# Embedding, gated linear recurrence and routed expert FFN with low-rank chunk

A Trainium2 kernel in raw Bass, and a series of changes to it. Each change is traced through the code, then its result is given.

The kernel handles 2048 tokens as four blocks of 512, each held as four 128-row tiles in `hidden`. The pool engine gathers text rows and image latents, the tensor engine projects the latents and computes gate, router, expert and down products as split high and low float32r matmuls, the scalar engine evaluates tanh, exp and sqrt, and the vector engine does normalisation, the scan and the products with PSUM. PSUM is used as four `ring` banks, two `turn` banks for transposes and two `rows` banks for 128-row outputs. Block 0 is started by a prologue; then a `Fori` of two trips runs `gates` for block i + 1 next to the experts and `down` of block i, and a tail finishes the last blocks. Counting semaphores, most with one increment per tile, bank or chunk, order all engines.

## The inputs

The reference program's inputs, by name, type and shape:

~~~text
x: int32 [2, 1024]
L0_tok_tok_emb: float32 [8000, 512]
L0_tok_codebook: float32 [4096, 64]
L0_tok_proj_w: float32 [512, 64]
L0_attn_W_in: float32 [1024, 512]
L0_attn_a_param: float32 [128]
L0_ffn_G: float32 [512, 8]
L0_ffn_gate_w: float32 [8, 64, 512]
L0_ffn_up_w: float32 [8, 64, 512]
L0_ffn_down_w: float32 [8, 512, 64]
L0_ffn_lora_A: float32 [8, 16, 512]
L0_ffn_lora_B: float32 [8, 512, 16]
~~~

## The kernel

This version passes the check below. Parts that the changes do not touch are left out, as marked.

~~~python
from contextlib import ExitStack
import concourse.bass as bass
from concourse import mybir
F32 = mybir.dt.float32
F32R = mybir.dt.float32r
I32 = mybir.dt.int32
ALU = mybir.AluOpType
ACT = mybir.ActivationFunctionType
X = mybir.AxisListType.X
P = 128
T = 2048
SEQ = 1024
D = 512
BT = 512
NB = T // BT
TT = BT // P
KC = D // P
E = 8
F = 64
R = 16
Q = 64
VOCAB = 8000
VQ = 4096
EPS = 1e-5
GC = KC + 1
LORA = KC
ORDER = (0, 1, 2, LORA, 3)
FW = 4096 + 512 + GC * D
PIECE = 1024
OUT_OF_RANGE = 1 << 20
ROUTE = 21
def tower_program(nc, ids, tok_emb, codebook, proj, w_in, a_param, router, w_ffn,
                  identity, selector, rank, out):
    ctx = ExitStack()
    with ctx:
        def sb(name, shape, dt=F32):
            return ctx.enter_context(nc.sbuf_tensor(name, shape, dt))
        def sem(name):
            return ctx.enter_context(nc.semaphore(name))
# ... lines 40 to 86 left out
        ring = [ctx.enter_context(nc.psum_tensor(f"ring{n}", [P, BT], F32)) for n in range(4)]
        turn = [ctx.enter_context(nc.psum_tensor(f"turn{n}", [P, D], F32)) for n in range(2)]
        rows = [ctx.enter_context(nc.psum_tensor(f"rows{n}", [P, D], F32)) for n in range(2)]
# ... lines 90 to 154 left out
        win_lo_pool = sem("win_lo_pool")
        ffn_lo_pool = sem("ffn_lo_pool")
        latents_split = sem("latents_split")
        x1_ready = sem("x1_ready")
        rstd1_ready = sem("rstd1_ready")
        rstd2_ready = sem("rstd2_ready")
        prod_lo_ready = sem("prod_lo_ready")
        GU, LA, DN = 0, 4096, 4096 + 512
        SCALE_A, SCALE_A2 = 10, 11
        WIN_DVE = 4
        FFN_DVE = 5
        ROWS_IN = 16 * TT
        def piece(n):
            return slice(n * PIECE, (n + 1) * PIECE)
        win_stage = [decay[:, 0:2, :], decay[:, 2:4, :], mix[:, 0:2, :], mix[:, 2:4, :]]
        ffn_stage = [chan[:, 2:4, :], prod[:, 0:2, :]]
        ffn_stage += [hidden[:, t:t + 2, :] for t in range(2 * TT, 4 * TT, 2)]
        ffn_stage += [prod[:, 0:2, :]]
        ffn_stage = [s.rearrange("p c t -> p (c t)") for s in ffn_stage]
        def x1_buffers(b):
            return (x2_hi, x2_lo) if isinstance(b, int) and b == 0 else (xg_hi, xg_lo)
        def win_raw(m):
            return (decay, mix)[m // 4][:, m % 4, :]
        def win_part(w, m):
            return w[:, m, :, :].rearrange("p k f -> p (k f)")
        def gu(w, c, g, k):
            at = GU + ((2 * c + g) * KC + k) * P
            return w[:, at:at + P]
        def register_wait_ends(eng):
            eng.sem_inc(wait_carrier, 1)
        block = ctx.enter_context(nc.Block())
        @block.sync
        def _(sp):
            sp.dma_start(ids_sb[:, :], ids).then_inc(ids_in, 16)
            for n, there in enumerate((None, latents_in_0[0], text_in_0[0], text_in_0[0])):
                if there is not None:
                    sp.wait_ge(there, ROWS_IN // 2)
                sp.dma_start(win_stage[n].rearrange("p c t -> p (c t)"),
                             w_in[:, piece(n)]).then_inc(win_in[n], 16)
                if n == 0:
                    sp.dma_start(router_raw[:, :, :], router).then_inc(small_in, 16)
                    sp.dma_start(select_raw, selector).then_inc(small_in, 16)
                    sp.dma_start(rank_sb[:, :, :], rank).then_inc(small_in, 16)
            sp.wait_ge(text_in_0[1], ROWS_IN // 2)
            for n in range(FW // PIECE):
                if n == 6:
                    sp.wait_ge(ffn_lo_dve, 2)
                sp.dma_start(ffn_stage[n], w_ffn[:, piece(n)]).then_inc(ffn_in[n], 16)
            with sp.Fori(0, T // P) as t:
                sp.wait_ge(finished, t + 1)
                sp.dma_start(out[t], hidden[:, t, :]).then_inc(stored, 16)
            sp.wait_ge(stored, 16 * (T // P))
        @block.tensor
        def _(pe):
            def split_product(acc, w_hi, w_lo, x_hi, x_lo, first, last):
                pe.matmul(acc, w_hi, x_hi, start=first, stop=False)
                pe.matmul(acc, w_hi, x_lo, start=False, stop=False)
                return pe.matmul(acc, w_lo, x_hi, start=False, stop=last)
            def turn_latents(b):
                pe.wait_ge(latents_split, 2 * (b + 2))
                for j in range(TT):
                    mm = pe.transpose(turn[1][:, j * P:(j + 1) * P],
                                      latent_parts[:, j, :].bitcast(F32), ident[:, :])
                mm.then_inc(latents_turned, 1)
            def project(b, j):
                pe.wait_ge(latent_T_ready, j // 2 + 1 if isinstance(b, int) and b == 0 else b + 2)
                for t in (j, j + 1):
                    if t >= 2:
                        pe.wait_ge(embedded, TT * b + t - 1)
                    lhs = latent_T[:, t * P:(t + 1) * P]
                    pe.matmul(rows[t % 2][:, :], lhs, proj_hi[:, :], start=True, stop=False)
                    pe.matmul(rows[t % 2][:, :], lhs, proj_lo[:, :], start=False, stop=True)\
                        .then_inc(proj_done, 1)
            def turn_normed(b, j, bank, normed_sem, done):
                pe.wait_ge(normed_sem, TT * b + j + 1)
                for c in range(KC):
                    mm = pe.transpose(turn[bank][:, c * P:(c + 1) * P],
                                      normed[:, j % 2, c * P:(c + 1) * P], ident[:, :])
                mm.then_inc(done, 1)
            def turn_1(b, j):
                if j >= 2:
                    pe.wait_ge(x1_lo_ready, TT * b + j - 1)
                turn_normed(b, j, j % 2, normed1, x1_turned)
            def turn_2(b, j, after_latents):
                if j == 0:
                    pe.wait_ge(mixed, TT * (b + 1))
                elif j == 1 and after_latents:
                    pe.wait_ge(latent_T_ready, b + 4)
                elif j >= 2:
                    pe.wait_ge(x2_lo_ready, TT * b + j - 1)
                turn_normed(b, j, j % 2, normed2, x2_turned)
            def turn_back(b, j):
                for t in (j, j + 1):
                    if t == 0:
                        pe.wait_ge(scanned, KC * (b + 1))
                    elif t >= 2:
                        pe.wait_ge(mixed, TT * b + t - 1)
                    for c in range(KC):
                        mm = pe.transpose(turn[(t + 1) % 2][:, c * P:(c + 1) * P],
                                          chan[:, c, t * P:(t + 1) * P], ident[:, :])
                    mm.then_inc(scan_turned, 1)
            def gate(b, m):
                x_hi, x_lo = x1_buffers(b)
                acc = ring[m % 4][:, :]
                if isinstance(b, int) and b == 0:
                    pe.wait_ge(win_hi_ready, m + 1)
                    if m < WIN_DVE:
                        pe.wait_ge(win_lo_dve, m + 1)
                    else:
                        pe.wait_ge(win_lo_pool, m - WIN_DVE + 1)
                if m >= 4:
                    pe.wait_ge(tanh_done, 2 * KC * b + m - 3)
                if m == 0:
                    pe.wait_ge(x1_hi_ready, TT * (b + 1))
                for k in range(KC):
                    pe.matmul(acc, win_hi[:, m, k, :], x_hi[:, k, :], start=(k == 0), stop=False)
                    pe.matmul(acc, win_lo[:, m, k, :], x_hi[:, k, :], start=False, stop=False)
                if m == 0:
                    pe.wait_ge(x1_lo_ready, TT * (b + 1))
                for k in range(KC):
                    mm = pe.matmul(acc, win_hi[:, m, k, :], x_lo[:, k, :],
                                   start=False, stop=(k == KC - 1))
                mm.then_inc(gate_done, 1)
            def gates(b, embed_next):
                gate(b, 0)
                gate(b, 1)
                gate(b, 2)
                turn_back(b - 1, 0)
                gate(b, 3)
                turn_back(b - 1, 2)
                gate(b, 4)
                if embed_next:
                    pe.wait_ge(mixed, TT * b - 1)
                    turn_latents(b + 1)
                gate(b, 5)
                turn_2(b - 1, 0, embed_next)
                turn_2(b - 1, 1, embed_next)
                gate(b, 6)
                turn_2(b - 1, 2, embed_next)
                turn_2(b - 1, 3, embed_next)
                if embed_next:
                    project(b + 1, 0)
                gate(b, 7)
                if embed_next:
                    project(b + 1, 2)
            def expert(b, c, g, bank):
                for k in range(KC):
                    mm = split_product(ring[bank][:, :], gu(ffn_hi, c, g, k), gu(ffn_lo, c, g, k),
                                       x2_hi[:, k, :], x2_lo[:, k, :], k == 0, k == KC - 1)
                mm.then_inc(expert_done, 1)
            def spread(bank, c):
                pe.matmul(ring[bank][:, :], select[:, c, :], weights_T,
                          start=True, stop=True).then_inc(spread_done, 1)
            def router_logits(b, after_gates):
                if after_gates:
                    pe.wait_ge(tanh_done, 2 * KC * (b + 1) + 5)
                pe.wait_ge(x2_hi_ready, TT * (b + 1))
                for k in range(KC):
                    pe.matmul(ring[0][:, :], router_w[:, k * 2 * E:k * 2 * E + P], x2_hi[:, k, :],
                              start=(k == 0), stop=False)
                pe.wait_ge(x2_lo_ready, TT * (b + 1))
                for k in range(KC):
                    mm = pe.matmul(ring[0][:, :], router_w[:, k * 2 * E:k * 2 * E + P],
                                   x2_lo[:, k, :], start=False, stop=(k == KC - 1))
                mm.then_inc(logits_done, 1)
            def experts(b, after_gates):
                def gate_read(m):
                    if after_gates:
                        pe.wait_ge(tanh_done, 2 * KC * (b + 1) + m + 1)
                gate_read(5)
                expert(b, 0, 0, 1)
                pe.wait_ge(logits_copied, b + 1)
                register_wait_ends(pe)
                for j in range(TT):
                    mm = pe.transpose(turn[0][:, j * 2 * E:(j + 1) * 2 * E],
                                      logits_T[:, j * P:(j + 1) * P], ident[0:2 * E, 0:2 * E])
                mm.then_inc(logits_turned, 1)
                gate_read(6)
                expert(b, 0, 1, 2)
                gate_read(7)
                expert(b, 1, 0, 3)
                expert(b, 1, 1, 0)
                pe.wait_ge(routed, ROUTE * (b + 1))
                register_wait_ends(pe)
                for j in range(TT):
                    mm = pe.transpose(turn[1][0:2 * E, j * P:(j + 1) * P],
                                      route_w[:, j, :].bitcast(F32), ident[:, :])
                mm.then_inc(weights_turned, 1)
                pe.wait_ge(gate_used, KC * b + 1)
                expert(b, 2, 0, 1)
                pe.wait_ge(weights_T_ready, b + 1)
                pe.wait_ge(up_used, KC * b + 1)
                spread(2, 0)
                pe.wait_ge(gate_used, KC * b + 2)
                expert(b, 2, 1, 3)
                pe.wait_ge(up_used, KC * b + 2)
                spread(0, 1)
                pe.wait_ge(weighted, GC * b + 1)
                expert(b, 3, 0, 2)
                pe.wait_ge(gate_used, KC * b + 3)
                expert(b, 3, 1, 1)
                pe.wait_ge(up_used, KC * b + 3)
                spread(3, 2)
                pe.wait_ge(weighted, GC * b + 2)
                for k in range(KC):
                    la = slice(LA + k * P, LA + (k + 1) * P)
                    mm = split_product(ring[0][:, :], ffn_hi[:, la], ffn_lo[:, la],
                                       x2_hi[:, k, :], x2_lo[:, k, :], k == 0, k == KC - 1)
                mm.then_inc(lora_done, 1)
                pe.wait_ge(gate_used, KC * b + 4)
                spread(2, LORA)
                pe.wait_ge(up_used, KC * b + 4)
                spread(1, 3)
            def down_part(b, j, first, last):
                for n in range(first, last):
                    c = ORDER[n]
                    if j == 0:
                        pe.wait_ge(prod_lo_ready, GC * b + n + 1)
                    dn = slice(DN + c * D, DN + (c + 1) * D)
                    mm = split_product(rows[j % 2][:, :], xg_hi[:, c, j * P:(j + 1) * P],
                                       xg_lo[:, c, j * P:(j + 1) * P],
                                       ffn_hi[:, dn], ffn_lo[:, dn], n == 0, n == GC - 1)
                if last == GC:
                    mm.then_inc(down_done, 1)
            def down(b, turn_1_next, turn_last):
                for j in (0, 1):
                    if turn_1_next:
                        pe.wait_ge(embedded, TT * (b + 2) + j + 3)
                    down_part(b, j, 0, GC - 1)
                    if turn_last:
                        turn_back(b + 1, 2 * j)
                for j in (0, 1):
                    down_part(b, j, GC - 1, GC)
                if turn_1_next:
                    turn_1(b + 2, 0)
                    turn_1(b + 2, 1)
                if turn_last:
                    turn_2(b + 1, 0, False)
                    turn_2(b + 1, 1, False)
                pe.wait_ge(finished, TT * b + 1)
                down_part(b, 2, 0, GC)
                if turn_1_next:
                    turn_1(b + 2, 2)
                if turn_last:
                    turn_2(b + 1, 2, False)
                    turn_2(b + 1, 3, False)
                pe.wait_ge(finished, TT * b + 2)
                down_part(b, 3, 0, GC)
                if turn_1_next:
                    turn_1(b + 2, 3)
            pe.wait_ge(ident_in, 16)
            for h in range(2):
                pe.wait_ge(latents_split, 2 * (h + 1))
                for j in (2 * h, 2 * h + 1):
                    mm = pe.transpose(turn[h][:, j * P:(j + 1) * P],
                                      latent_parts[:, j, :].bitcast(F32), ident[:, :])
                mm.then_inc(latents_turned, 1)
                if h == 0:
                    pe.wait_ge(proj_hi_ready, 1)
                    pe.wait_ge(small_lo_ready, 1)
                project(0, 2 * h)
            for j in range(TT):
                turn_1(0, j)
            gate(0, 0)
            turn_latents(1)
            gate(0, 1)
            project(1, 0)
            gate(0, 2)
            project(1, 2)
            gate(0, 3)
            gate(0, 4)
            turn_1(1, 0)
# ... lines 427 to 431 left out
            gate(0, 7)
            pe.wait_ge(ffn_hi_ready, FW // PIECE)
            pe.wait_ge(ffn_lo_dve, FFN_DVE)
            pe.wait_ge(ffn_lo_pool, FW // PIECE - FFN_DVE)
            pe.wait_ge(small_lo_ready, 2)
            pe.wait_ge(select_ready, 1)
            with pe.Fori(0, NB - 2) as i:
                gates(i + 1, True)
                router_logits(i, True)
                experts(i, True)
                down(i, True, False)
            gates(NB - 1, False)
            router_logits(NB - 2, True)
            experts(NB - 2, True)
            down(NB - 2, False, True)
            router_logits(NB - 1, False)
            experts(NB - 1, False)
            down(NB - 1, False, False)
        @block.scalar
        def _(act):
            def high_x(b, j, bank, turned, x_hi, ready):
                act.wait_ge(turned, TT * b + j + 1)
                act.activation(x_hi[:, 0:KC, j * P:(j + 1) * P],
                               turn[bank][:, :].rearrange("p (c t) -> p c t", c=KC),
                               ACT.Copy).then_inc(ready, 1)
            def high_1(b, j):
                high_x(b, j, j % 2, x1_turned, x1_buffers(b)[0], x1_hi_ready)
            def high_2(b, j):
                high_x(b, j, j % 2, x2_turned, x2_hi, x2_hi_ready)
            def copy_latents(b):
                act.wait_ge(latents_turned, b + 2)
                act.activation(latent_T[:, :], turn[1][:, :], ACT.Copy).then_inc(latent_T_ready, 1)
            def copy_latents_0(h):
                act.wait_ge(latents_turned, h + 1)
                half = slice(h * BT // 2, (h + 1) * BT // 2)
                act.activation(latent_T[:, half], turn[h][:, half], ACT.Copy)\
                    .then_inc(latent_T_ready, 1)
            def gate_tanh(b, m):
                if not (isinstance(b, int) and b == 0):
                    act.wait_ge(scanned, KC * (b - 1) + m // 2 + 1)
                act.wait_ge(gate_done, 2 * KC * b + m + 1)
                act.activation((decay if m % 2 else mix)[:, m // 2, :], ring[m % 4][:, :],
                               ACT.Tanh, scale=0.5).then_inc(tanh_done, 1)
            def decays(b, c):
                act.wait_ge(tanh_done, 2 * KC * b + 2 * c + 2)
                act.wait_ge(gated, KC * b + c + 1)
                act.activation(mix[:, c, :], decay[:, c, :], ACT.Exp,
                               bias=ap_sb[:, SCALE_A2:SCALE_A2 + 1],
                               scale=ap_sb[:, SCALE_A2:SCALE_A2 + 1]).then_inc(exp_done, 1)
                act.activation(decay[:, c, :], decay[:, c, :], ACT.Exp,
                               bias=ap_sb[:, SCALE_A:SCALE_A + 1],
                               scale=ap_sb[:, SCALE_A:SCALE_A + 1]).then_inc(exp_done, 1)
            def roots(b):
                for c in range(KC):
                    act.wait_ge(clamped, KC * b + c + 1)
                    act.activation(mix[:, c, :], mix[:, c, :], ACT.Sqrt, bias=quarter[:, 0:1],
                                   scale=-0.25).then_inc(mix_ready, 1)
            def gates(b, embed_next):
                for m in range(4):
                    gate_tanh(b, m)
                decays(b, 0)
                gate_tanh(b, 4)
                if embed_next:
                    copy_latents(b + 1)
                gate_tanh(b, 5)
                high_2(b - 1, 0)
                high_2(b - 1, 1)
                decays(b, 1)
                gate_tanh(b, 6)
                high_2(b - 1, 2)
                high_2(b - 1, 3)
                gate_tanh(b, 7)
                decays(b, 2)
            def silu(b, c):
                act.wait_ge(expert_done, 2 * KC * b + 2 * c + 1)
                if c == 3:
                    act.wait_ge(prod_lo_ready, GC * b + 1)
                act.activation(prod[:, c % 3, :], ring[(1, 3, 1, 2)[c]][:, :],
                               ACT.Tanh, scale=0.5).then_inc(silu_tanh, 1)
            def high_prod(b, n):
                c = ORDER[n]
                act.wait_ge(weighted, GC * b + n + 1)
                act.activation(xg_hi[:, c, :], prod[:, c % 3, :], ACT.Copy)\
                    .then_inc(prod_hi_ready, 1)
            def experts(b, recur_next):
                act.wait_ge(logits_done, b + 1)
                act.activation(logits_T, ring[0][0:2 * E, :], ACT.Copy)\
                    .then_inc(logits_copied, 1)
                if recur_next:
                    decays(b + 1, KC - 1)
                silu(b, 0)
                act.wait_ge(routed, ROUTE * b + 3)
                act.activation(route[:, 1, :, :], route[:, 0, :, :], ACT.Exp)\
                    .then_inc(route_exp, 1)
                silu(b, 1)
                act.wait_ge(weights_turned, b + 1)
                act.activation(weights_T, turn[1][0:2 * E, :], ACT.Copy)\
                    .then_inc(weights_T_ready, 1)
                silu(b, 2)
                high_prod(b, 0)
                if recur_next:
                    roots(b + 1)
                high_prod(b, 1)
                silu(b, 3)
                high_prod(b, 2)
                act.wait_ge(lora_done, b + 1)
                act.wait_ge(prod_lo_ready, GC * b + 2)
                act.activation(prod[:, LORA % 3, :], ring[0][:, :], ACT.Copy)\
                    .then_inc(lora_copied, 1)
                high_prod(b, 3)
                high_prod(b, 4)
            def high_win(m):
                act.wait_ge(win_in[m // 2], 16)
                act.activation(win_part(win_hi, m), win_raw(m), ACT.Copy)\
                    .then_inc(win_hi_ready, 1)
            def high_ffn(n):
                act.wait_ge(ffn_in[n], 16)
                act.activation(ffn_hi[:, piece(n)], ffn_stage[n], ACT.Copy)\
                    .then_inc(ffn_hi_ready, 1)
            act.dma_start(ap_sb[:, 0:1], a_param).then_inc(a_in, 16)
            act.dma_start(proj_raw, proj).then_inc(proj_in, 16)
            act.dma_start(ident[:, :], identity).then_inc(ident_in, 16)
            act.wait_ge(soft_dve, 2)
            act.activation(ap_sb[:, 3:4], ap_sb[:, 2:3], ACT.Exp).then_inc(soft_act, 1)
            act.wait_ge(soft_dve, 3)
            act.activation(ap_sb[:, 5:6], ap_sb[:, 4:5], ACT.Ln).then_inc(soft_act, 1)
            act.wait_ge(proj_in, 16)
            act.activation(proj_hi[:, :], proj_raw, ACT.Copy).then_inc(proj_hi_ready, 1)
            high_win(0)
            high_win(1)
            copy_latents_0(0)
            copy_latents_0(1)
            act.wait_ge(small_in, 16 * 3)
            act.wait_ge(pool_set, 4)
            act.activation(router_hi_lo[:, :, 0:E], router_raw[:, :, :], ACT.Copy)\
                .then_inc(router_hi_ready, 1)
            act.activation(select[:, :, :].rearrange("p c r -> p (c r)"), select_raw, ACT.Copy)\
                .then_inc(select_ready, 1)
            high_win(2)
            high_win(3)
            high_1(0, 0)
            high_1(0, 1)
            for m in range(4, 2 * KC):
                high_win(m)
            high_1(0, 2)
            high_1(0, 3)
            for n in range(4):
                high_ffn(n)
            act.wait_ge(soft_dve, 13)
            act.wait_ge(win_lo_dve, WIN_DVE)
            act.wait_ge(win_lo_pool, 2 * KC - WIN_DVE)
            gate_tanh(0, 0)
            copy_latents(1)
# ... lines 585 to 614 left out
        def _(dve):
            def statistics(b, j, stats, moments, added, done):
                for t in (j, j + 1):
                    dve.wait_ge(added, TT * b + t + 1)
                    register_wait_ends(dve)
                    dve.bn_stats(stats[:, t, :], hidden[:, TT * b + t, :]).then_inc(done, 1)
                for t in (j, j + 1):
                    dve.wait_ge(done, 2 * (TT * b + j) + 1 + t - j)
                    register_wait_ends(dve)
                    dve.bn_aggr(moments[:, t, :], stats[:, t, :]).then_inc(done, 1)
            def embed(b, j):
                if isinstance(b, int) and b == 0:
                    dve.wait_ge(text_in_0[j // 2], ROWS_IN // 2)
                elif j == 0:
                    dve.wait_ge(text_in, ROWS_IN * b)
                for t in (j, j + 1):
                    dve.wait_ge(proj_done, TT * b + t + 1)
                    dve.tensor_tensor(hidden[:, TT * b + t, :], hidden[:, TT * b + t, :],
                                      rows[t % 2][:, :], ALU.add).then_inc(embedded, 1)
                statistics(b, j, stats1, moments1, embedded, stats1_done)
# ... lines 635 to 640 left out
            def normalise(b, j, moments, rstd, done):
                dve.tensor_scalar(normed[:, j % 2, :], hidden[:, TT * b + j, :],
                                  moments[:, j, 0:1], rstd[:, j, :], ALU.subtract, ALU.mult)\
                    .then_inc(done, 1)
# ... lines 645 to 651 left out
            def norm_1(b, j):
                first = isinstance(b, int) and b == 0
                if first and j in (0, 2):
                    dve.wait_ge(rstd1_ready, j + 2)
                elif j == 0:
                    dve.wait_ge(rstd1_ready, 2 * (b + 2))
                if j >= 2:
                    dve.wait_ge(x1_turned, TT * b + j - 1)
                normalise(b, j, moments1, rstd1, normed1)
            def low_1(b, j):
                low_x(b, j, j % 2, *x1_buffers(b), x1_hi_ready, x1_lo_ready)
# ... lines 663 to 668 left out
            def low_2(b, j):
                low_x(b, j, j % 2, x2_hi, x2_lo, x2_hi_ready, x2_lo_ready)
# ... lines 671 to 675 left out
            def clamp(b, c):
                dve.wait_ge(exp_done, 2 * (KC * b + c) + 1)
                dve.tensor_scalar(mix[:, c, :], mix[:, c, :], 1.0, None, ALU.min)\
                    .then_inc(clamped, 1)
            def recur(b, c):
                dve.wait_ge(mix_ready, KC * b + c + 1)
                dve.tensor_tensor(chan[:, c, :], chan[:, c, :], mix[:, c, :], ALU.mult)\
                    .then_inc(b_ready, 1)
                dve.wait_ge(b_ready, KC * b + c + 1)
                if c == 0:
                    dve.wait_ge(carried, b + 1)
                dve.tensor_tensor_scan(chan[:, c, :], decay[:, c, :], chan[:, c, :],
                                       initial=carry[:, c, :], op0=ALU.mult, op1=ALU.add)\
                    .then_inc(scanned, 1)
                if c == KC - 1:
                    dve.wait_ge(scanned, KC * (b + 1))
                    dve.tensor_tensor(carry[:, :, :], chan[:, :, BT - 1:BT],
                                      keep[:, b, :].unsqueeze(2), ALU.mult).then_inc(carried, 1)
# ... lines 694 to 698 left out
                def over(n):
                    return route1[:, n, :, :].to_broadcast([P, *wide])
# ... lines 701 to 748 left out
            def silu_up(b, c):
                gate_bank, up_bank = ((1, 2), (3, 0), (1, 3), (2, 1))[c]
                slot = prod[:, c % 3, :]
                dve.wait_ge(silu_tanh, KC * b + c + 1)
                dve.scalar_tensor_tensor(slot, slot, 1.0, ring[gate_bank][:, :],
                                         ALU.add, ALU.mult).then_inc(gate_used, 1)
                dve.wait_ge(gate_used, KC * b + c + 1)
                dve.wait_ge(expert_done, 2 * KC * b + 2 * c + 2)
                dve.tensor_tensor(slot, slot, ring[up_bank][:, :], ALU.mult).then_inc(up_used, 1)
            def weigh(b, n):
                c = ORDER[n]
                slot = prod[:, c % 3, :]
                if c == LORA:
                    dve.wait_ge(lora_copied, b + 1)
                else:
                    dve.wait_ge(up_used, KC * b + c + 1)
                dve.wait_ge(spread_done, GC * b + n + 1)
                dve.tensor_tensor(slot, slot, ring[(2, 0, 3, 2, 1)[n]][:, :], ALU.mult)\
                    .then_inc(weighted, 1)
            def finish(b, j):
                dve.wait_ge(down_done, TT * b + j + 1)
                dve.tensor_tensor(hidden[:, TT * b + j, :], hidden[:, TT * b + j, :],
                                  rows[j % 2][:, :], ALU.add).then_inc(finished, 1)
            def low_win(m):
                dve.wait_ge(win_hi_ready, m + 1)
                dve.tensor_tensor(win_part(win_lo, m), win_raw(m),
                                  win_part(win_hi, m).bitcast(F32), ALU.subtract)\
                    .then_inc(win_lo_dve, 1)
            def low_ffn(n):
                dve.wait_ge(ffn_hi_ready, n + 1)
                dve.tensor_tensor(ffn_lo[:, piece(n)], ffn_stage[n],
                                  ffn_hi[:, piece(n)].bitcast(F32), ALU.subtract)\
                    .then_inc(ffn_lo_dve, 1)
            dve.memset(hidden[:, 0:TT, :], 0.0).then_inc(zeroed, 1)
            dve.wait_ge(ids_in, 16)
            dve.tensor_scalar(idx_tmp[:, 0, :], ids_sb[:, :], 0.0, float(OUT_OF_RANGE),
# ... lines 785 to 791 left out
                .then_inc(idx_step, 1)
            dve.tensor_tensor(text_idx[:, :], ids_sb[:, :], idx_tmp[:, 0, :], ALU.max)\
                .then_inc(idx_step, 1)
            dve.wait_ge(a_in, 16)
            def col(n):
                return ap_sb[:, n:n + 1]
            dve.tensor_scalar(col(1), col(0), -1.0, None, ALU.mult).then_inc(soft_dve, 1)
            dve.wait_ge(soft_dve, 1)
            dve.tensor_tensor(col(2), col(0), col(1), ALU.min).then_inc(soft_dve, 1)
            dve.memset(hidden[:, TT:2 * TT, :], 0.0).then_inc(zeroed, 1)
            dve.wait_ge(soft_act, 1)
            dve.tensor_scalar(col(4), col(3), 1.0, None, ALU.add).then_inc(soft_dve, 1)
            dve.wait_ge(soft_dve, 3)
            dve.tensor_scalar(col(6), col(4), 1.0, None, ALU.subtract).then_inc(soft_dve, 1)
            dve.wait_ge(soft_dve, 4)
            dve.tensor_scalar(col(7), col(6), 0.0, None, ALU.is_equal).then_inc(soft_dve, 1)
            dve.wait_ge(soft_dve, 5)
            dve.tensor_tensor(col(6), col(6), col(7), ALU.add).then_inc(soft_dve, 1)
            dve.wait_ge(soft_act, 2)
# ... lines 811 to 820 left out
            dve.wait_ge(soft_dve, 11)
            dve.tensor_scalar(col(SCALE_A), col(9), -4.0, None, ALU.mult).then_inc(soft_dve, 1)
            dve.tensor_scalar(col(SCALE_A2), col(9), -8.0, None, ALU.mult).then_inc(soft_dve, 1)
            dve.wait_ge(proj_hi_ready, 1)
            dve.tensor_tensor(proj_lo[:, :], proj_raw, proj_hi[:, :].bitcast(F32), ALU.subtract)\
                .then_inc(small_lo_ready, 1)
            def split_latents_0(h):
                at, raw = slice(2 * h, 2 * h + 2), latents[:, 0, 2 * h:2 * h + 2, :]
                dve.wait_ge(latents_in_0[h], ROWS_IN // 2)
                dve.tensor_copy(latent_parts[:, at, 0:Q], raw).then_inc(latents_split, 1)
                dve.wait_ge(latents_split, 2 * h + 1)
                dve.tensor_tensor(latent_parts[:, at, Q:2 * Q], raw,
                                  latent_parts[:, at, 0:Q].bitcast(F32), ALU.subtract)\
                    .then_inc(latents_split, 1)
            split_latents_0(0)
            low_win(0)
            split_latents_0(1)
            embed(0, 0)
            embed(0, 2)
            dve.wait_ge(select_ready, 1)
            norm_1(0, 0)
            norm_1(0, 1)
            norm_1(0, 2)
            low_1(0, 0)
            norm_1(0, 3)
            low_1(0, 1)
            low_1(0, 2)
            low_1(0, 3)
            for m in range(1, WIN_DVE):
                low_win(m)
            dve.wait_ge(router_hi_ready, 1)
            dve.tensor_tensor(router_hi_lo[:, :, E:2 * E], router_raw[:, :, :],
                              router_hi_lo[:, :, 0:E].bitcast(F32), ALU.subtract)\
                .then_inc(small_lo_ready, 1)
            dve.memset(keep[:, :, :], 1.0).then_inc(zeroed, 1)
            dve.wait_ge(zeroed, 3)
            for b in range(NB):
                if (b + 1) * BT % SEQ == 0:
                    dve.memset(keep[:, b, :], 0.0).then_inc(zeroed, 1)
            dve.memset(carry[:, :, :], 0.0).then_inc(carried, 1)
            for n in range(4):
# ... lines 862 to 881 left out
            for c in range(KC):
                recur(0, c)
            def gates(b, embed_next):
                mix_in(b - 1, 0)
                mix_in(b - 1, 2)
                gate_x(b, 0)
                norm_2(b - 1, 0)
                norm_2(b - 1, 1)
                gate_x(b, 1)
                norm_2(b - 1, 2)
                low_2(b - 1, 0)
                norm_2(b - 1, 3)
                low_2(b - 1, 1)
                gate_x(b, 2)
                low_2(b - 1, 2)
                low_2(b - 1, 3)
                if embed_next:
                    embed(b + 1, 0)
                gate_x(b, 3)
                for c in range(KC - 1):
                    clamp(b, c)
                if embed_next:
                    embed(b + 1, 2)
            def experts(b, recur_next):
                route_steps(b, 1, 3)
                if recur_next:
                    clamp(b + 1, KC - 1)
                silu_up(b, 0)
                route_steps(b, 4, ROUTE)
                silu_up(b, 1)
                weigh(b, 0)
                silu_up(b, 2)
                weigh(b, 1)
                if recur_next:
                    recur(b + 1, 0)
                    recur(b + 1, 1)
                silu_up(b, 3)
                weigh(b, 2)
                if recur_next:
                    recur(b + 1, 2)
                weigh(b, 3)
                weigh(b, 4)
                if recur_next:
                    recur(b + 1, 3)
            with dve.Fori(0, NB - 2) as i:
                gates(i + 1, True)
                experts(i, True)
                norm_1(i + 2, 0)
                norm_1(i + 2, 1)
                finish(i, 0)
                finish(i, 1)
                norm_1(i + 2, 2)
                low_1(i + 2, 0)
# ... lines 935 to 960 left out
        def _(pool):
            def gather(b, idx, table, rows_of, dst, done, tiles=range(TT)):
                if b > 1:
                    pool.wait_ge(done, ROWS_IN * (b - 1))
                for j in tiles:
                    t = TT * b + j
                    pool.indirect_dma_start(
                        out=dst(j), out_offset=None, in_=table,
                        in_offset=bass.IndirectOffsetOnAxis(ap=idx[:, t:t + 1], axis=0),
                        bounds_check=rows_of - 1, oob_is_err=False).then_inc(done, 16)
            def gather_text(b, done=text_in, tiles=range(TT)):
                gather(b, text_idx, tok_emb, VOCAB, lambda j: hidden[:, TT * b + j, :], done, tiles)
            def gather_latents(b, done=latents_in, tiles=range(TT)):
                gather(b, image_idx, codebook, VQ, lambda j: latents[:, b % 2, j, :], done, tiles)
            def split_latents(b, slot):
                pool.wait_ge(latents_in, ROWS_IN * b)
                pool.wait_ge(latents_turned, b + 1)
                register_wait_ends(pool)
                raw = latents[:, slot, :, :]
                pool.tensor_copy(latent_parts[:, :, 0:Q], raw).then_inc(latents_split, 1)
                pool.wait_ge(latents_split, 2 * b + 3)
                register_wait_ends(pool)
                pool.tensor_tensor(latent_parts[:, :, Q:2 * Q], raw,
                                   latent_parts[:, :, 0:Q].bitcast(F32), ALU.subtract)\
                    .then_inc(latents_split, 1)
            def inverse_std(b, moments, rstd, stats_done, done, count, first=0, last=TT):
                pool.wait_ge(stats_done, 2 * (TT * b + last))
                register_wait_ends(pool)
                pool.tensor_scalar(rstd[:, first:last, :], moments[:, first:last, 1:2], EPS, None,
                                   ALU.add).then_inc(done, 1)
                pool.wait_ge(done, count + 1)
                pool.tensor_tensor(rstd[:, first:last, :], rstd[:, first:last, :],
                                   minus_half[:, first:last, :], ALU.pow).then_inc(done, 1)
            def whole_x(b, c):
                x_hi, x_lo = x1_buffers(b)
                if c == 0:
                    pool.wait_ge(x1_lo_ready, TT * (b + 1))
                    if not (isinstance(b, int) and b == 0):
                        pool.wait_ge(scan_turned, TT * b)
                pool.tensor_tensor(chan[:, c, :], x_hi[:, c, :].bitcast(F32),
                                   x_lo[:, c, :].bitcast(F32), ALU.add).then_inc(x1_ready, 1)
            def gates(b):
                whole_x(b, 0)
                whole_x(b, 1)
                inverse_std(b - 1, moments2, rstd2, stats2_done, rstd2_ready, 2 * (b - 1))
                whole_x(b, 2)
                whole_x(b, 3)
            def experts(b, embed_next):
                if embed_next:
                    inverse_std(b + 2, moments1, rstd1, stats1_done, rstd1_ready, 2 * (b + 3))
                for n, c in enumerate(ORDER):
                    pool.wait_ge(prod_hi_ready, GC * b + n + 1)
                    pool.tensor_tensor(xg_lo[:, c, :], prod[:, c % 3, :],
                                       xg_hi[:, c, :].bitcast(F32), ALU.subtract)\
                        .then_inc(prod_lo_ready, 1)
            def low_win(m):
                pool.wait_ge(win_hi_ready, m + 1)
                pool.tensor_tensor(win_part(win_lo, m), win_raw(m),
                                   win_part(win_hi, m).bitcast(F32), ALU.subtract)\
                    .then_inc(win_lo_pool, 1)
# ... lines 1021 to 1028 left out
            pool.memset(router_w[:, :].bitcast(F32), 0.0).then_inc(pool_set, 1)
            pool.wait_ge(pool_set, 1)
            pool.wait_ge(idx_step, 4)
            for h in range(2):
                half = (2 * h, 2 * h + 1)
                gather_latents(0, latents_in_0[h], half)
                pool.wait_ge(zeroed, 1)
                pool.wait_ge(idx_step, 5)
                gather_text(0, text_in_0[h], half)
            gather_latents(1)
            pool.wait_ge(pool_set, 3)
            inverse_std(0, moments1, rstd1, stats1_done, rstd1_ready, 0, 0, 2)
            inverse_std(0, moments1, rstd1, stats1_done, rstd1_ready, 2, 2, 4)
            split_latents(1, 1)
            for m in range(WIN_DVE, 2 * KC):
                low_win(m)
            pool.wait_ge(zeroed, 2)
            gather_text(1)
            pool.wait_ge(latents_split, 6)
            pool.memset(latents[:, :, :, :], 0.0).then_inc(pool_set, 1)
            pool.wait_ge(small_lo_ready, 1)
            whole_x(0, 0)
# ... lines 1051 to 1061 left out
            pool.wait_ge(ffn_lo_pool, FW // PIECE - FFN_DVE)
            pool.memset(hidden[:, 2 * TT:4 * TT, :], 0.0).then_inc(pool_set, 1)
            pool.wait_ge(pool_set, 6)
            gather_text(2)
# ... lines 1066 to 1074 left out
def kernel(x, L0_tok_tok_emb, L0_tok_codebook, L0_tok_proj_w, L0_attn_W_in, L0_attn_a_param,
# ... lines 1076 to 1079 left out
    def chunks(w):
        return np.asarray(w).reshape(-1, P, KC, P).transpose(3, 0, 2, 1)
# ... lines 1082 to 1109 left out
    for name, a in arrays.items():
        arrays[name] = a = np.ascontiguousarray(a)
        args[name] = nc.dram_tensor(name, a.shape, mybir.dt.from_np(a.dtype),
                                    kind="ExternalInput").ap()
    out = nc.dram_tensor("out", (T // P, P, D), F32, kind="ExternalOutput").ap()
# ... lines 1115 to 1118 left out
~~~

## The check

Each version is built for the chip and then run in the instruction-level simulator with its race detector on. The run must end, and the outputs must be finite and agree with the reference within bounds. A version can fail by a data race (a PSUM bank conflict among them), a semaphore race, a deadlock, NaN or inf, wrong values, a read of memory that it has not written, or a refusal by the build. The simulator fills memory that was never written with NaN and refuses most reads of bytes that still belong to an earlier tile.

## Change 1, to the kernel above

~~~diff
--- before.py
+++ after.py
@@ -210,6 +210,9 @@
                 pe.matmul(acc, w_hi, x_hi, start=first, stop=False)
                 pe.matmul(acc, w_hi, x_lo, start=False, stop=False)
                 return pe.matmul(acc, w_lo, x_hi, start=False, stop=last)
+            def keep_warm(n):
+                for _ in range(n):
+                    pe.transpose(ring[3][:, 0:P], ident[:, :], ident[:, :])
             def turn_latents(b):
                 pe.wait_ge(latents_split, 2 * (b + 2))
                 for j in range(TT):
@@ -255,7 +258,6 @@
                     mm.then_inc(scan_turned, 1)
             def gate(b, m):
                 x_hi, x_lo = x1_buffers(b)
-                acc = ring[m % 4][:, :]
                 if isinstance(b, int) and b == 0:
                     pe.wait_ge(win_hi_ready, m + 1)
                     if m < WIN_DVE:
@@ -264,39 +266,36 @@
                         pe.wait_ge(win_lo_pool, m - WIN_DVE + 1)
                 if m >= 4:
                     pe.wait_ge(tanh_done, 2 * KC * b + m - 3)
-                if m == 0:
-                    pe.wait_ge(x1_hi_ready, TT * (b + 1))
-                for k in range(KC):
-                    pe.matmul(acc, win_hi[:, m, k, :], x_hi[:, k, :], start=(k == 0), stop=False)
-                    pe.matmul(acc, win_lo[:, m, k, :], x_hi[:, k, :], start=False, stop=False)
-                if m == 0:
-                    pe.wait_ge(x1_lo_ready, TT * (b + 1))
-                for k in range(KC):
-                    mm = pe.matmul(acc, win_hi[:, m, k, :], x_lo[:, k, :],
-                                   start=False, stop=(k == KC - 1))
+                elif not (isinstance(b, int) and b == 0):
+                    pe.wait_ge(tanh_done, 2 * KC * (b - 1) + m + 5)
+                parts = 1 if m else 2
+                for h in range(parts):
+                    if m == 0:
+                        pe.wait_ge(x1_lo_ready, TT * b + (h + 1) * TT // 2)
+                    at = slice(h * BT // parts, (h + 1) * BT // parts)
+                    for k in range(KC):
+                        mm = split_product(ring[m % 4][:, at], win_hi[:, m, k, :],
+                                           win_lo[:, m, k, :], x_hi[:, k, at], x_lo[:, k, at],
+                                           k == 0, k == KC - 1)
                 mm.then_inc(gate_done, 1)
             def gates(b, embed_next):
-                gate(b, 0)
-                gate(b, 1)
-                gate(b, 2)
+                for m in range(4):
+                    gate(b, m)
                 turn_back(b - 1, 0)
-                gate(b, 3)
+                gate(b, 4)
                 turn_back(b - 1, 2)
-                gate(b, 4)
+                gate(b, 5)
                 if embed_next:
                     pe.wait_ge(mixed, TT * b - 1)
                     turn_latents(b + 1)
-                gate(b, 5)
+                gate(b, 6)
                 turn_2(b - 1, 0, embed_next)
                 turn_2(b - 1, 1, embed_next)
-                gate(b, 6)
+                gate(b, 7)
                 turn_2(b - 1, 2, embed_next)
                 turn_2(b - 1, 3, embed_next)
                 if embed_next:
                     project(b + 1, 0)
-                gate(b, 7)
-                if embed_next:
-                    project(b + 1, 2)
             def expert(b, c, g, bank):
                 for k in range(KC):
                     mm = split_product(ring[bank][:, :], gu(ffn_hi, c, g, k), gu(ffn_lo, c, g, k),
@@ -384,7 +383,7 @@
                     if turn_last:
                         turn_back(b + 1, 2 * j)
                 for j in (0, 1):
-                    down_part(b, j, GC - 1, GC)
+                    down_part(b, j, 3, GC)
                 if turn_1_next:
                     turn_1(b + 2, 0)
                     turn_1(b + 2, 1)
@@ -413,8 +412,13 @@
                     pe.wait_ge(proj_hi_ready, 1)
                     pe.wait_ge(small_lo_ready, 1)
                 project(0, 2 * h)
-            for j in range(TT):
-                turn_1(0, j)
+            keep_warm(24)
+            turn_1(0, 0)
+            turn_1(0, 1)
+            keep_warm(4)
+            turn_1(0, 2)
+            turn_1(0, 3)
+            keep_warm(8)
             gate(0, 0)
             turn_latents(1)
             gate(0, 1)
@@ -438,6 +442,7 @@
             with pe.Fori(0, NB - 2) as i:
                 gates(i + 1, True)
                 router_logits(i, True)
+                project(i + 2, 2)
                 experts(i, True)
                 down(i, True, False)
             gates(NB - 1, False)
@@ -489,18 +494,18 @@
             def gates(b, embed_next):
                 for m in range(4):
                     gate_tanh(b, m)
+                gate_tanh(b, 4)
                 decays(b, 0)
-                gate_tanh(b, 4)
+                gate_tanh(b, 5)
                 if embed_next:
                     copy_latents(b + 1)
-                gate_tanh(b, 5)
+                decays(b, 1)
+                gate_tanh(b, 6)
                 high_2(b - 1, 0)
                 high_2(b - 1, 1)
-                decays(b, 1)
-                gate_tanh(b, 6)
+                gate_tanh(b, 7)
                 high_2(b - 1, 2)
                 high_2(b - 1, 3)
-                gate_tanh(b, 7)
                 decays(b, 2)
             def silu(b, c):
                 act.wait_ge(expert_done, 2 * KC * b + 2 * c + 1)
@@ -913,16 +918,14 @@
                 silu_up(b, 2)
                 weigh(b, 1)
                 if recur_next:
-                    recur(b + 1, 0)
-                    recur(b + 1, 1)
+                    for c in range(3):
+                        recur(b + 1, c)
                 silu_up(b, 3)
                 weigh(b, 2)
                 if recur_next:
-                    recur(b + 1, 2)
+                    recur(b + 1, 3)
                 weigh(b, 3)
                 weigh(b, 4)
-                if recur_next:
-                    recur(b + 1, 3)
             with dve.Fori(0, NB - 2) as i:
                 gates(i + 1, True)
                 experts(i, True)
~~~

The change reorders tensor- and scalar-engine gates and vector-engine recur, splits gate 0 into halves, adds keep_warm calls, moves the second project call behind router_logits, and alters a down_part range. Two things are to be checked: whether gate writes a ring bank only after gate_tanh has read it, and whether down adds each n exactly once into rows[0] and rows[1].

In the scalar engine's `gates`, `gate_tanh(b, m)` runs for m = 0 to 7 in order, and tanh m of block b brings `tanh_done` to 8b + m + 1. `gate` writes `ring[m % 4]`. For m >= 4 it waits for 8b + m - 3, the read by tanh m - 4. For m < 4 and b > 0 the new line waits for 8(b - 1) + m + 5, the read by tanh m + 4 of the block before. The `keep_warm` calls write `ring[3]` before `gate(0, 0)`. The first place holds.

In `down`, tiles j = 0 and 1 take `down_part(b, j, 0, GC - 1)`, n = 0, 1, 2, 3, then `down_part(b, j, 3, GC)`, n = 3, 4. Only n == 0 starts a group, and nothing else writes `rows[j % 2]` between the two calls. The Trainium skill's PSUM page says that a matmul without the start flag adds where the bit is set. `ORDER[3]` is `LORA`, so that product enters twice. `finish` adds the bank to `hidden`, and two tiles of every four carry a doubled low-rank term.

Verdict: it gives wrong values.

Result: the version gave wrong values.

~~~text
output 0 (2, 1024, 512): relative error 5.192e-01 (under 2e-2 is asked for); farthest at (1, 629, 470): -22.715408325195312 for -10.529215812683105
~~~

## Change 2, to the kernel above

~~~diff
--- before.py
+++ after.py
@@ -210,6 +210,9 @@
                 pe.matmul(acc, w_hi, x_hi, start=first, stop=False)
                 pe.matmul(acc, w_hi, x_lo, start=False, stop=False)
                 return pe.matmul(acc, w_lo, x_hi, start=False, stop=last)
+            def keep_warm(n):
+                for _ in range(n):
+                    pe.transpose(ring[3][:, 0:P], ident[:, :], ident[:, :])
             def turn_latents(b):
                 pe.wait_ge(latents_split, 2 * (b + 2))
                 for j in range(TT):
@@ -255,7 +258,6 @@
                     mm.then_inc(scan_turned, 1)
             def gate(b, m):
                 x_hi, x_lo = x1_buffers(b)
-                acc = ring[m % 4][:, :]
                 if isinstance(b, int) and b == 0:
                     pe.wait_ge(win_hi_ready, m + 1)
                     if m < WIN_DVE:
@@ -264,32 +266,32 @@
                         pe.wait_ge(win_lo_pool, m - WIN_DVE + 1)
                 if m >= 4:
                     pe.wait_ge(tanh_done, 2 * KC * b + m - 3)
-                if m == 0:
-                    pe.wait_ge(x1_hi_ready, TT * (b + 1))
-                for k in range(KC):
-                    pe.matmul(acc, win_hi[:, m, k, :], x_hi[:, k, :], start=(k == 0), stop=False)
-                    pe.matmul(acc, win_lo[:, m, k, :], x_hi[:, k, :], start=False, stop=False)
-                if m == 0:
-                    pe.wait_ge(x1_lo_ready, TT * (b + 1))
-                for k in range(KC):
-                    mm = pe.matmul(acc, win_hi[:, m, k, :], x_lo[:, k, :],
-                                   start=False, stop=(k == KC - 1))
+                elif not (isinstance(b, int) and b == 0):
+                    pe.wait_ge(tanh_done, 2 * KC * (b - 1) + m + 5)
+                parts = 1 if m else 2
+                for h in range(parts):
+                    if m == 0:
+                        pe.wait_ge(x1_lo_ready, TT * b + (h + 1) * TT // 2)
+                    at = slice(h * BT // parts, (h + 1) * BT // parts)
+                    for k in range(KC):
+                        mm = split_product(ring[m % 4][:, at], win_hi[:, m, k, :],
+                                           win_lo[:, m, k, :], x_hi[:, k, at], x_lo[:, k, at],
+                                           k == 0, k == KC - 1)
                 mm.then_inc(gate_done, 1)
             def gates(b, embed_next):
-                gate(b, 0)
-                gate(b, 1)
-                gate(b, 2)
+                for m in range(4):
+                    gate(b, m)
                 turn_back(b - 1, 0)
-                gate(b, 3)
+                gate(b, 4)
                 turn_back(b - 1, 2)
-                gate(b, 4)
+                gate(b, 5)
                 if embed_next:
                     pe.wait_ge(mixed, TT * b - 1)
                     turn_latents(b + 1)
-                gate(b, 5)
+                gate(b, 6)
                 turn_2(b - 1, 0, embed_next)
                 turn_2(b - 1, 1, embed_next)
-                gate(b, 6)
+                gate(b, 7)
                 turn_2(b - 1, 2, embed_next)
                 turn_2(b - 1, 3, embed_next)
                 if embed_next:
@@ -380,11 +382,11 @@
                 for j in (0, 1):
                     if turn_1_next:
                         pe.wait_ge(embedded, TT * (b + 2) + j + 3)
-                    down_part(b, j, 0, GC - 1)
+                    down_part(b, j, 0, 3)
                     if turn_last:
                         turn_back(b + 1, 2 * j)
                 for j in (0, 1):
-                    down_part(b, j, GC - 1, GC)
+                    down_part(b, j, 3, GC)
                 if turn_1_next:
                     turn_1(b + 2, 0)
                     turn_1(b + 2, 1)
@@ -413,8 +415,13 @@
                     pe.wait_ge(proj_hi_ready, 1)
                     pe.wait_ge(small_lo_ready, 1)
                 project(0, 2 * h)
-            for j in range(TT):
-                turn_1(0, j)
+            keep_warm(24)
+            turn_1(0, 0)
+            turn_1(0, 1)
+            keep_warm(4)
+            turn_1(0, 2)
+            turn_1(0, 3)
+            keep_warm(8)
             gate(0, 0)
             turn_latents(1)
             gate(0, 1)
@@ -438,6 +445,7 @@
             with pe.Fori(0, NB - 2) as i:
                 gates(i + 1, True)
                 router_logits(i, True)
+                project(i + 2, 2)
                 experts(i, True)
                 down(i, True, False)
             gates(NB - 1, False)
@@ -489,18 +497,18 @@
             def gates(b, embed_next):
                 for m in range(4):
                     gate_tanh(b, m)
+                gate_tanh(b, 4)
                 decays(b, 0)
-                gate_tanh(b, 4)
+                gate_tanh(b, 5)
                 if embed_next:
                     copy_latents(b + 1)
-                gate_tanh(b, 5)
+                decays(b, 1)
+                gate_tanh(b, 6)
                 high_2(b - 1, 0)
                 high_2(b - 1, 1)
-                decays(b, 1)
-                gate_tanh(b, 6)
+                gate_tanh(b, 7)
                 high_2(b - 1, 2)
                 high_2(b - 1, 3)
-                gate_tanh(b, 7)
                 decays(b, 2)
             def silu(b, c):
                 act.wait_ge(expert_done, 2 * KC * b + 2 * c + 1)
@@ -913,16 +921,14 @@
                 silu_up(b, 2)
                 weigh(b, 1)
                 if recur_next:
-                    recur(b + 1, 0)
-                    recur(b + 1, 1)
+                    for c in range(3):
+                        recur(b + 1, c)
                 silu_up(b, 3)
                 weigh(b, 2)
                 if recur_next:
-                    recur(b + 1, 2)
+                    recur(b + 1, 3)
                 weigh(b, 3)
                 weigh(b, 4)
-                if recur_next:
-                    recur(b + 1, 3)
             with dve.Fori(0, NB - 2) as i:
                 gates(i + 1, True)
                 experts(i, True)
~~~

The change reorders tensor- and scalar-engine gates and vector-engine recur, splits gate 0 into halves, adds keep_warm calls and a project call after router_logits, and re-cuts down's ranges. Two things are to be checked: whether gate_done advances by exactly 2 * KC per block, as gate_tanh counts it, and whether project rewrites a rows bank only after embed has read it.

In the tensor engine's `gates` the new lines issue m = 0 to 7, and the old `gate(b, 7)` still stands below `project(b + 1, 0)`. `gate_done` rises 9 times per call against 2 * KC = 8. In the first trip, b = 1, the first `gate(1, 7)` releases `gate_tanh(1, 7)`, which reads `ring[3]` and brings `tanh_done` to 16. The second `gate(1, 7)` writes `ring[3]` after waiting for only 8 + 7 - 3 = 12.

Between the two calls the tensor engine waits on `normed2`, `x2_lo_ready` and `latent_T_ready`. The scalar engine's part in these, `high_2(0, 1)` and `copy_latents(2)`, precedes `gate_tanh(1, 7)` in its queue. The read and the write of that bank are unordered, which can be a PSUM collision on the chip too.

`project(b + 1, 2)` also runs twice, in `gates` and as `project(i + 2, 2)`. The second call repeats waits on `embedded` already met, so it can rewrite `rows[0]` before `embed` has read tile 2. It follows `router_logits`, so the `ring[3]` fault is met first.

Verdict: it fails with a data race.

Result: the version failed with a data race.

~~~text
PsumBankConflict: PSUM bank conflict (core 0): PE WRITE(ring3) and the earlier Activation READ(ring3) both use PSUM bank 3, partitions 0-31, and nothing orders them: the earlier instruction is Activation instruction #69 and engine PE is only synchronized with Activation instructions through #68. Two engines may not access one 2048-byte PSUM bank within the same 32-partition quadrant at the same time, reads included and whether or not their bytes overlap (here partitions 0-127 on Activation and 0-127 on PE): the bank is one single-ported RAM per partition and the hardware does not arbitrate. On trn2 the NEFF runs to completion and NRT reports TRAINIUM_NC_ERROR_TYPE_PSUM_COLLISION (NRT_EXEC_COMPLETED_WITH_ERR, code 1004), a colliding read can return corrupted data and a colliding Activation or DVE write is mostly dropped; measured for every pairing of a PE write, an Activation read or write and a DVE read or write in one block, clean across quadrants and across banks. Order the two with a semaphore wait, or put them on different banks. (neuron-cc's scheduler fences such pairs, in a pass concourse does not run; Tile serializes the accesses to each PSUM bank.)
[cut]
~~~

## Change 3, to the kernel above

~~~diff
--- before.py
+++ after.py
@@ -161,7 +161,7 @@
         prod_lo_ready = sem("prod_lo_ready")
         GU, LA, DN = 0, 4096, 4096 + 512
         SCALE_A, SCALE_A2 = 10, 11
-        WIN_DVE = 4
+        WIN_DVE = 3
         FFN_DVE = 5
         ROWS_IN = 16 * TT
         def piece(n):
@@ -186,15 +186,13 @@
         @block.sync
         def _(sp):
             sp.dma_start(ids_sb[:, :], ids).then_inc(ids_in, 16)
-            for n, there in enumerate((None, latents_in_0[0], text_in_0[0], text_in_0[0])):
-                if there is not None:
-                    sp.wait_ge(there, ROWS_IN // 2)
+            for n in range(4):
                 sp.dma_start(win_stage[n].rearrange("p c t -> p (c t)"),
                              w_in[:, piece(n)]).then_inc(win_in[n], 16)
-                if n == 0:
+                if n == 1:
                     sp.dma_start(router_raw[:, :, :], router).then_inc(small_in, 16)
                     sp.dma_start(select_raw, selector).then_inc(small_in, 16)
-                    sp.dma_start(rank_sb[:, :, :], rank).then_inc(small_in, 16)
+            sp.dma_start(rank_sb[:, :, :], rank).then_inc(small_in, 16)
             sp.wait_ge(text_in_0[1], ROWS_IN // 2)
             for n in range(FW // PIECE):
                 if n == 6:
@@ -560,7 +558,6 @@
             high_win(0)
             high_win(1)
             copy_latents_0(0)
-            copy_latents_0(1)
             act.wait_ge(small_in, 16 * 3)
             act.wait_ge(pool_set, 4)
             act.activation(router_hi_lo[:, :, 0:E], router_raw[:, :, :], ACT.Copy)\
@@ -568,6 +565,7 @@
             act.activation(select[:, :, :].rearrange("p c r -> p (c r)"), select_raw, ACT.Copy)\
                 .then_inc(select_ready, 1)
             high_win(2)
+            copy_latents_0(1)
             high_win(3)
             high_1(0, 0)
             high_1(0, 1)
@@ -798,7 +796,6 @@
             dve.tensor_scalar(col(1), col(0), -1.0, None, ALU.mult).then_inc(soft_dve, 1)
             dve.wait_ge(soft_dve, 1)
             dve.tensor_tensor(col(2), col(0), col(1), ALU.min).then_inc(soft_dve, 1)
-            dve.memset(hidden[:, TT:2 * TT, :], 0.0).then_inc(zeroed, 1)
             dve.wait_ge(soft_act, 1)
             dve.tensor_scalar(col(4), col(3), 1.0, None, ALU.add).then_inc(soft_dve, 1)
             dve.wait_ge(soft_dve, 3)
@@ -834,20 +831,21 @@
                     .then_inc(latents_split, 1)
             split_latents_0(0)
             low_win(0)
+            embed(0, 0)
             split_latents_0(1)
-            embed(0, 0)
-            embed(0, 2)
+            low_win(1)
             dve.wait_ge(select_ready, 1)
             norm_1(0, 0)
             norm_1(0, 1)
+            low_1(0, 0)
+            low_1(0, 1)
+            embed(0, 2)
+            low_win(2)
             norm_1(0, 2)
-            low_1(0, 0)
             norm_1(0, 3)
-            low_1(0, 1)
             low_1(0, 2)
             low_1(0, 3)
-            for m in range(1, WIN_DVE):
-                low_win(m)
+            dve.memset(hidden[:, TT:2 * TT, :], 0.0).then_inc(zeroed, 1)
             dve.wait_ge(router_hi_ready, 1)
             dve.tensor_tensor(router_hi_lo[:, :, E:2 * E], router_raw[:, :, :],
                               router_hi_lo[:, :, 0:E].bitcast(F32), ALU.subtract)\
@@ -1035,9 +1033,9 @@
                 pool.wait_ge(zeroed, 1)
                 pool.wait_ge(idx_step, 5)
                 gather_text(0, text_in_0[h], half)
-            gather_latents(1)
             pool.wait_ge(pool_set, 3)
             inverse_std(0, moments1, rstd1, stats1_done, rstd1_ready, 0, 0, 2)
+            gather_latents(1)
             inverse_std(0, moments1, rstd1, stats1_done, rstd1_ready, 2, 2, 4)
             split_latents(1, 1)
             for m in range(WIN_DVE, 2 * KC):
~~~

The change lowers WIN_DVE to 3, drops waits before the w_in loads, and reorders startup work on the scalar, vector and pool engines, including the second hidden memset. Two things are to be checked: whether the waits among split_latents_0, copy_latents_0, embed and inverse_std form no cycle, and whether zeroed orders that memset before gather_text(1).

`split_latents_0(0)` waits for its gather and lifts `latents_split` to 2. `copy_latents_0(0)` then gives `latent_T_ready` 1, `project(0, 0)` gives `proj_done` 2, and `embed(0, 0)` brings `stats1_done` to 4 for the first `inverse_std`. `split_latents_0(1)` lifts `latents_split` to 4, and `copy_latents_0(1)`, now behind `high_win(2)`, gives `latent_T_ready` 2. `project(0, 2)` finds `embedded` at 2 and lets `turn_1(0, 0)` feed `low_1(0, 0)`. `embed(0, 2)` then reaches `stats1_done` 8 for the second `inverse_std`; `gather_latents(1)` before it has no wait, since b is 1. Every wait points to earlier work, so no cycle forms.

`zeroed` counts `hidden[:, 0:TT, :]`, the moved memset, then `keep`. The Trainium skill's PSUM page calls the VectorE queue strict FIFO, so `pool.wait_ge(zeroed, 2)` covers the moved memset before `gather_text(1)`. Up to that memset the vector engine needs nothing from pool after the second `inverse_std`, so the wait ends. `WIN_DVE` 3 leaves three `low_win` calls on vector and five on pool, eight in all. The dropped waits named gathers into `latents` and `hidden`, while the `w_in` loads write `decay` and `mix`.

Verdict: it passes the check.

Result: the version passed the check.

## Change 4, to the kernel above

~~~diff
--- before.py
+++ after.py
@@ -210,6 +210,9 @@
                 pe.matmul(acc, w_hi, x_hi, start=first, stop=False)
                 pe.matmul(acc, w_hi, x_lo, start=False, stop=False)
                 return pe.matmul(acc, w_lo, x_hi, start=False, stop=last)
+            def keep_warm(n):
+                for _ in range(n):
+                    pe.transpose(ring[3][:, 0:P], ident[:, :], ident[:, :])
             def turn_latents(b):
                 pe.wait_ge(latents_split, 2 * (b + 2))
                 for j in range(TT):
@@ -255,7 +258,6 @@
                     mm.then_inc(scan_turned, 1)
             def gate(b, m):
                 x_hi, x_lo = x1_buffers(b)
-                acc = ring[m % 4][:, :]
                 if isinstance(b, int) and b == 0:
                     pe.wait_ge(win_hi_ready, m + 1)
                     if m < WIN_DVE:
@@ -264,39 +266,36 @@
                         pe.wait_ge(win_lo_pool, m - WIN_DVE + 1)
                 if m >= 4:
                     pe.wait_ge(tanh_done, 2 * KC * b + m - 3)
-                if m == 0:
-                    pe.wait_ge(x1_hi_ready, TT * (b + 1))
-                for k in range(KC):
-                    pe.matmul(acc, win_hi[:, m, k, :], x_hi[:, k, :], start=(k == 0), stop=False)
-                    pe.matmul(acc, win_lo[:, m, k, :], x_hi[:, k, :], start=False, stop=False)
-                if m == 0:
-                    pe.wait_ge(x1_lo_ready, TT * (b + 1))
-                for k in range(KC):
-                    mm = pe.matmul(acc, win_hi[:, m, k, :], x_lo[:, k, :],
-                                   start=False, stop=(k == KC - 1))
+                elif not (isinstance(b, int) and b == 0):
+                    pe.wait_ge(tanh_done, 2 * KC * (b - 1) + m + 5)
+                parts = 1 if m else 2
+                for h in range(parts):
+                    if m == 0:
+                        pe.wait_ge(x1_lo_ready, TT * b + (h + 1) * TT // 2)
+                    at = slice(h * BT // parts, (h + 1) * BT // parts)
+                    for k in range(KC):
+                        mm = split_product(ring[m % 4][:, at], win_hi[:, m, k, :],
+                                           win_lo[:, m, k, :], x_hi[:, k, at], x_lo[:, k, at],
+                                           k == 0, k == KC - 1)
                 mm.then_inc(gate_done, 1)
             def gates(b, embed_next):
-                gate(b, 0)
-                gate(b, 1)
-                gate(b, 2)
+                for m in range(4):
+                    gate(b, m)
                 turn_back(b - 1, 0)
-                gate(b, 3)
+                gate(b, 4)
                 turn_back(b - 1, 2)
-                gate(b, 4)
+                gate(b, 5)
                 if embed_next:
                     pe.wait_ge(mixed, TT * b - 1)
                     turn_latents(b + 1)
-                gate(b, 5)
+                gate(b, 6)
                 turn_2(b - 1, 0, embed_next)
                 turn_2(b - 1, 1, embed_next)
-                gate(b, 6)
+                gate(b, 7)
                 turn_2(b - 1, 2, embed_next)
                 turn_2(b - 1, 3, embed_next)
                 if embed_next:
                     project(b + 1, 0)
-                gate(b, 7)
-                if embed_next:
-                    project(b + 1, 2)
             def expert(b, c, g, bank):
                 for k in range(KC):
                     mm = split_product(ring[bank][:, :], gu(ffn_hi, c, g, k), gu(ffn_lo, c, g, k),
@@ -380,7 +379,7 @@
                 for j in (0, 1):
                     if turn_1_next:
                         pe.wait_ge(embedded, TT * (b + 2) + j + 3)
-                    down_part(b, j, 0, GC - 1)
+                    down_part(b, j, 0, 3)
                     if turn_last:
                         turn_back(b + 1, 2 * j)
                 for j in (0, 1):
@@ -438,6 +437,7 @@
             with pe.Fori(0, NB - 2) as i:
                 gates(i + 1, True)
                 router_logits(i, True)
+                project(i + 2, 2)
                 experts(i, True)
                 down(i, True, False)
             gates(NB - 1, False)
@@ -489,18 +489,18 @@
             def gates(b, embed_next):
                 for m in range(4):
                     gate_tanh(b, m)
+                gate_tanh(b, 4)
                 decays(b, 0)
-                gate_tanh(b, 4)
+                gate_tanh(b, 5)
                 if embed_next:
                     copy_latents(b + 1)
-                gate_tanh(b, 5)
+                decays(b, 1)
+                gate_tanh(b, 6)
                 high_2(b - 1, 0)
                 high_2(b - 1, 1)
-                decays(b, 1)
-                gate_tanh(b, 6)
+                gate_tanh(b, 7)
                 high_2(b - 1, 2)
                 high_2(b - 1, 3)
-                gate_tanh(b, 7)
                 decays(b, 2)
             def silu(b, c):
                 act.wait_ge(expert_done, 2 * KC * b + 2 * c + 1)
@@ -913,16 +913,14 @@
                 silu_up(b, 2)
                 weigh(b, 1)
                 if recur_next:
-                    recur(b + 1, 0)
-                    recur(b + 1, 1)
+                    for c in range(3):
+                        recur(b + 1, c)
                 silu_up(b, 3)
                 weigh(b, 2)
                 if recur_next:
-                    recur(b + 1, 2)
+                    recur(b + 1, 3)
                 weigh(b, 3)
                 weigh(b, 4)
-                if recur_next:
-                    recur(b + 1, 3)
             with dve.Fori(0, NB - 2) as i:
                 gates(i + 1, True)
                 experts(i, True)
~~~

The change reorders tensor- and scalar-engine gates and vector-engine recur, splits gate 0 into halves, moves the second project call behind router_logits, and alters a down_part range. Two things are to be checked: whether down adds every n below GC exactly once into rows[0] and rows[1], and whether embed has read both rows banks before down_part writes them.

In `down`, tiles j = 0 and 1 take `down_part(b, j, 0, 3)`, which is n = 0, 1, 2, and then `down_part(b, j, GC - 1, GC)`, which is range(4, 5), so n = 4 alone. GC is 5, and n = 3 is in neither range. Tiles 2 and 3 take `down_part(b, 2, 0, GC)` and `down_part(b, 3, 0, GC)`, all five. `ORDER[3]` is `LORA`, so `rows[0]` and `rows[1]` never receive the product of `xg_hi` and `xg_lo` chunk 4 for the first two tiles. n = 4 still ends the group and raises `down_done`, so no wait notices the gap.

`project(i + 2, 2)` writes both `rows` banks before `experts(i)` and `down(i)` on the same engine. `down` waits for `embedded` TT * (b + 2) + 3 before `rows[0]` and + 4 before `rows[1]`, which are the `embed` reads of tiles 2 and 3. That place holds. `finish` adds the incomplete banks to `hidden`, and half of the tiles go to `out` without the low-rank term.

Verdict: it gives wrong values.

Result: the version gave wrong values.

~~~text
output 0 (2, 1024, 512): relative error 5.192e-01 (under 2e-2 is asked for); farthest at (1, 629, 470): 1.6569830179214478 for -10.529215812683105
~~~

## Change 5, on top of change 3

~~~diff
--- before.py
+++ after.py
@@ -796,6 +796,7 @@
             dve.tensor_scalar(col(1), col(0), -1.0, None, ALU.mult).then_inc(soft_dve, 1)
             dve.wait_ge(soft_dve, 1)
             dve.tensor_tensor(col(2), col(0), col(1), ALU.min).then_inc(soft_dve, 1)
+            dve.memset(hidden[:, TT:2 * TT, :], 0.0).then_inc(zeroed, 1)
             dve.wait_ge(soft_act, 1)
             dve.tensor_scalar(col(4), col(3), 1.0, None, ALU.add).then_inc(soft_dve, 1)
             dve.wait_ge(soft_dve, 3)
~~~

The change adds a memset of hidden[:, TT:2 * TT, :] that increments zeroed, early in the vector engine's setup. Two things are to be checked: whether the wait for zeroed at 3 implies that the memset of keep to 1.0 has finished, and whether the pool's wait for zeroed at 2 puts gather_text(1) after every memset of its hidden rows.

The vector engine raises `zeroed` in this order: the memset of `hidden[:, 0:TT, :]` to 1, the added memset to 2, the memset of the same `hidden[:, TT:2 * TT, :]` that the version it starts from has behind `low_1(0, 3)` to 3, and `keep` to 4. `dve.wait_ge(zeroed, 3)` is thus met without the memset of `keep` to 1.0. That is one fault, but it lies behind the late `hidden` memset in the queue, so the other is met first.

`pool.wait_ge(zeroed, 2)` is met by the added memset. The pool's waits before it, among them `stats1_done` 8, `latents_in`, `latents_turned` 2 and `win_hi_ready` up to 8, need nothing of the late memset: `high_win(7)` precedes `high_1(0, 2)`, which feeds `low_1(0, 2)`. `gather_text(1)` then writes tiles 4 to 7 and counts on `text_in`, for which the late memset does not wait. Two writes of the same rows are unordered, and a memset landing second clears the token rows of block 1.

Verdict: it fails with a data race.

Result: the version failed with a data race.

~~~text
RaceCondition: Single-core race (core 0)
WRITE(hidden) without proper synchronization with prior op WRITE(hidden) that updates text_in to 16, but this WRITE only waited on text_in >= 0. The prior op is SDMA packets on SWDGE queue 0 (qPoolDynamic) engines 0,1,2,3,4,5,6,7,8,9,10,11,12,13,14,15 (#12 on engine 0).
Prior Instruction I-2827 :  PL DMACopy out=[dt.float32@hidden_set+2048:[[8192, 128], [1, 512]]] in=[dt.float32@tok_emb_set:[[512, 8000], [1, 512]], dt.int32@text_idx_set+4:[[16, 128], [1, 1]], R[Pool_val_7999_2825]] queue=qPoolDynamic mode=Copy oob_is_err=False cce_op=AluOpType.bypass single_packet=False ant_dge_precooked=False  update:S[text_in]+=16
Current Instruction I-1903 : DVE Memset out=[dt.float32@hidden_set+2048:[[8192, 128], [1, 2048]]] mode=Const constant=0  update:S[zeroed]++1
~~~
